# A change to a kernel

A Trainium2 kernel in raw Bass. Each change is traced through the code before it is run; then its result is given, and at the end why.

## The kernel

This version passes the check below. Parts that the changes do not touch are left out, as marked.

~~~python
from contextlib import ExitStack
import concourse.bass as bass
from concourse import mybir
F32 = mybir.dt.float32
F32R = mybir.dt.float32r
BF16 = mybir.dt.bfloat16
I32 = mybir.dt.int32
I16 = mybir.dt.int16
ALU = mybir.AluOpType
ACT = mybir.ActivationFunctionType
AX = mybir.AxisListType
P = 128
LN_EPS = 1e-5
PI = 3.141592653589793
Y0 = (1.0 / (4.0 * PI)) ** 0.5
Y1 = (3.0 / (4.0 * PI)) ** 0.5
REC = 32
C_ONE, C_CUT, C_DIR, C_DST, C_OWN = 20, 21, 22, 25, 26
NF = C_ONE + 1
M_SCALED, M_SA, M_SB, M_VA, M_ALL = 0, 1, 2, 3, 6
N_SUMS = 8
def plan(n_nodes, n_edges):
    nb = -(-n_nodes // P)
    gt = 4
    gsz = gt * P
    groups = (n_edges + nb * (gsz - 1)) // gsz
    groups += 1 - groups % 2
    ep = max(k for k in range(1, P + 1) if n_edges % k == 0)
    return nb, gt, gsz, groups, ep, n_edges // ep
def over_groups(engine, groups, body):
    body(0, 0)
    body(1, 1)
    with engine.Fori(0, (groups - 5) // 2, 1) as i:
        body(2 * i + 2, 0)
        body(2 * i + 3, 1)
    body(groups - 3, 0)
    body(groups - 2, 1)
    body(groups - 1, 0)
def gnn_resnorm(nc, x, src, dst, edge_f, edge_r, edge_w, ws_self, ws_neigh, bs,
                w_in_s, w_in_v, wf1, bf1, w_f2, bf2, w1_s, w1_v, w2_s, w2_v, out):
    N, D = x.shape
    E = src.shape[0]
    LAYERS = ws_self.shape[0]
    C = w_in_s.shape[0]
    K = D // P
    NB, GT, GSZ, G, EP, ET = plan(N, E)
    T = G * GT
    NP = NB * P
    TAIL = N - (NB - 1) * P
    SH = GSZ.bit_length() - 1
    SLICES = [(s, min(s + 512, NP)) for s in range(0, NP, 512)]
    ST = 5
    assert C == P and D == 4 * P and ET % (2 * ST) == 0 and GSZ == 1 << SH and LAYERS == 3
    slots = nc.dram_tensor("edge_slots", (P * T, REC), F32, kind="Internal").ap()
    table = nc.dram_tensor("node_rows", (NP, D), F32, kind="Internal").ap()
    with ExitStack() as ctx:
        def sb(name, shape, dt=F32):
            return ctx.enter_context(nc.sbuf_tensor(name, shape, dt))
        def sem(name):
            return ctx.enter_context(nc.semaphore(name))
        def at(offset, name, shape, dt=F32):
            return nc.alloc_sbuf_tensor_at(name, shape, dt, offset=offset)
        ps = ctx.enter_context(nc.psum_tensor("ps", [P, 8, 512], F32))
        psf = ps[:, :, :].rearrange("p b n -> p (b n)")
        bias = sb("bias", [P, D])
        WIN = sb("WIN", [P, 2, P])
# ... lines 67 to 69 left out
        tmp = sb("tmp", [P, 2, 2, D])
        bf_raw = tmp[0:3, 0, 0, :]
        bf_perm = tmp[0:3, 0, 1, :].rearrange("p (j f) -> p j f", j=4)
        bf_rest = tmp[0:3, 1, :, :]
        ones3 = sb("ones3", [3, P], BF16)
        sel3 = sb("sel3", [3, 3])
        ident = sb("ident", [P, P])
        lower = sb("lower", [P, P])
        ones = sb("ones", [P, P])
        half = sb("half", [P, 1])
        iota_n = sb("iota_n", [P, NP], I16)
        iota_g = sb("iota_g", [1, G, NB])
        dst_f = sb("dst_f", [P, T])
        own_f = sb("own_f", [P, T])
        dst_idx = sb("dst_idx", [P, T], I32)
        blocks_before = sb("blocks_before", [1, G])
        group_block = sb("group_block", [1, G], I32)
        pair_block = sb("pair_block", [1, G], I32)
        inv_deg = sb("inv_deg", [P, NB])
# ... lines 89 to 92 left out
        small = sb("small", [P, 10, NB])
        degree_row = sb("degree_row", [1, 1])
        many = sb("many", [1, 1], I32)
# ... lines 96 to 98 left out
        R_AT = -(-nc.sbuf_base // 64) * 64
        R_HT = R_AT + 4 * NB * NP
        R_G = R_HT + 8 * K * NP
        R_WS = R_G + 8 * NB * D
        R_WN = R_WS + 8 * K * D
        R_RAW = R_WN + 8 * K * D
        assert R_RAW + 4 * K * D + 4 * ET <= nc.sbuf_usable_end, (R_RAW + 4 * K * D + 4 * ET, nc.sbuf_usable_end)
        AT = at(R_AT, "AT", [P, NB * NP])
        AT_r = at(R_AT, "AT_r", [P, NB, NP], F32R)
        HT = at(R_HT, "HT", [P, 2, K, NP], F32R)
        GN = at(R_G, "GN", [P, 2, NB, D], F32R)
# ... lines 110 to 119 left out
        E_rec = srt[:, 4 * n_buckets:4 * n_buckets + ET * REC]
# ... lines 121 to 131 left out
        place_f = ht[:, 11 * ET:12 * ET]
        place_i = ht[:, 12 * ET:13 * ET].bitcast(I32)
        place_lo = ht[:, 13 * ET:14 * ET].bitcast(I32)
        place_hi = ht[:, 14 * ET:15 * ET].bitcast(I32)
        norm = ht[:, 15 * ET:18 * ET]
        SHARE = T // 2
        share = at(R_WS, "share", [P, SHARE * REC])
        oh_dst = at(R_WN, "oh_dst", [P, 4, NP], BF16)
        oh_own = at(R_WN + 8 * NP, "oh_own", [P, 4, P], BF16)
        deg_part = at(R_WN, "deg_part", [P, NP])[:, :]
        NC = 1024
        counts_sb = x_in[:, :, :].rearrange("p u n -> p (u n)")
        X = at(R_WN, "X", [P, NB, D])
        XT = at(R_HT + 4 * K * NP, "XT", [P, K, NP])
        TAB = at(R_AT + 4 * K * NP, "TAB", [P, K, NP])
        NA = N_SUMS * P
        agg = at(R_AT, "agg", [P, NB * NA])
        o = R_AT + 4 * NB * NA
        WF = at(o, "WF", [P, 2, 4, P], F32R)
# ... lines 151 to 186 left out
        assert half_agg == K * NP
        agg_t = at(R_HT, "agg_t", [P, 2, 8, P])
        sv = at(R_HT + 8192, "sv", [P, 2, 4, P])
        s_tmp = at(R_HT + 12288, "s_tmp", [P, 2, 3, P])
        s = {name: sem(name) for name in (
            "edges_loaded", "x_loaded_0", "x_loaded_1", "x_loaded_2", "x_loaded_3", "weights_loaded",
            "edge_weights_loaded", "raw_loaded", "bias_loaded", "w_hi", "w_split", "pads_written",
            "consts_made", "zeroed", "sort_step", "counts_ready", "blocks_known", "totals_ready", "edge_copied", "norm_sq",
            "norm_ready", "staged", "scattered_0", "scattered_1", "rec_loaded", "rec_split",
            "one_hots", "tile_summed", "block_added", "counts_copied", "counts_added", "deg_part", "deg_ready", "inv_ready",
            "max_ready", "max_turned", "many_ready", "at_ready", "h_turned", "ht_hi", "ht_done", "g_ready", "g_hi",
            "g_done", "dense_ready", "dense_step", "h_ready", "z_ready", "x_turned", "xt_copied", "var_ready", "std_ready", "x1_ready", "table_ready", "table_copied",
            "table_written", "prep", "staged_f", "f_turned", "ft_copied", "hid_ready",
            "hid_abs", "hid_exp", "hid_ln", "hid_done", "w_ready", "msg_ready", "dot_step", "dot_begun", "act_turns", "hid_full", "hid_hi", "vb_hi", "vb_lo", "rec_hi",
            "va_ready", "edges_summed", "agg_added", "agg_zeroed", "filter_prep", "idx_copied",
            "turns", "agg_turned", "agg_copied", "s_ready", "s_step", "v_copied", "sv_ready", "o_ready",
            "z_step", "out_ready", "written")}
        gathered = [[sem(f"gathered_{h}_{k}") for k in range(GT)] for h in range(2)]
        block = ctx.enter_context(nc.Block())
        def atleast(eng, semaphore, value):
            if not isinstance(value, int) or value > 0:
                eng.wait_ge(semaphore, value)
        class Chain:
            def __init__(self, eng, semaphore):
                self.eng, self.semaphore, self.n = eng, semaphore, 0
            def __call__(self, instruction):
                instruction.then_inc(self.semaphore, 1)
                self.n += 1
                self.eng.wait_ge(self.semaphore, self.n)
        PREPARED = 11
        SORTED = 24
        HALVES = ET // ST
        @block.sync
        def _(sp):
            sp.dma_start(dst_i, dst.rearrange("(p t) -> p t", p=EP)).then_inc(s["edges_loaded"], 16)
            sp.dma_start(src_i, src.rearrange("(p t) -> p t", p=EP)).then_inc(s["edges_loaded"], 16)
            sp.dma_start(r_raw, edge_r.rearrange("(p t) c -> p (t c)", p=EP)).then_inc(s["edges_loaded"], 16)
            sp.dma_start(w_raw, edge_w.rearrange("(p t) -> p t", p=EP)).then_inc(s["edges_loaded"], 16)
            sp.dma_start(f_raw, edge_f.rearrange("(p t) c -> p (t c)", p=EP)).then_inc(s["edges_loaded"], 16)
            sp.dma_start(raw[:, :, :], ws_neigh[0, :, :].rearrange("(k p) n -> p k n", p=P)).then_inc(s["raw_loaded"], 16)
            def load_x(b, load):
                n = P if b < NB - 1 else TAIL
                sp.dma_start(x_in[0:n, load % 4, :], x[b * P:b * P + n, :]).then_inc(s[f"x_loaded_{load % 4}"], 16)
            for b in range(4):
                load_x(b, b)
            sp.wait_ge(s["zeroed"], 2)
            slot_rows = slots.rearrange("(p t) c -> p (t c)", p=P)
            n = T // 4 * REC
            for i in range(4):
                sp.dma_start(slot_rows[:, i * n:(i + 1) * n], pads[:, :]).then_inc(s["pads_written"], 16)
            sp.wait_ge(s["zeroed"], 3)
            for buf, w in ((WIN[:, 0, :], w_in_s), (WIN[:, 1, :], w_in_v), *((wf1_raw[q:q + NF - 1, :], wf1) for q in range(0, P, 32)),
                           *((wf1_raw[q + NF - 1:q + NF, :], bf1.rearrange("(a f) -> a f", a=1))
# ... lines 240 to 246 left out
            sp.dma_start(raw[:, :, :], ws_self[0, :, :].rearrange("(k p) n -> p k n", p=P)).then_inc(s["raw_loaded"], 16)
            sp.wait_ge(s["scattered_0"], 16 * ST * (HALVES // 2))
            sp.wait_ge(s["scattered_1"], 16 * ST * (HALVES // 2))
            for i in range(2):
                sp.wait_ge(s["rec_split"], 2 * i)
                sp.dma_start(share[:, :], slot_rows[:, i * SHARE * REC:(i + 1) * SHARE * REC]).then_inc(s["rec_loaded"], 16)
            with sp.Fori(0, LAYERS - 1, 1) as i:
                for u, w in ((0, ws_neigh), (1, ws_self)):
# ... lines 255 to 257 left out
                sp.wait_ge(s["dense_step"], 2 * NB * i + 2 * NB)
                sp.dma_start(bias[:, :], bs[bass.ds(i + 1, 1), :].to_broadcast([P, D])).then_inc(s["bias_loaded"], 16)
            for b in range(4):
                load_x(b, NB + b)
# ... lines 262 to 311 left out
            def add_counts(g, h):
                pool.wait_ge(s["counts_copied"], g + 1)
                atleast(pool, s["counts_added"], g)
                pool.sem_inc(s["turns"], 1)
                b = nc.gpsimd.value_load(group_block[0:1, bass.ds(g, 1)], min_val=0, max_val=NB - 1)
                a = AT[:, bass.ds(b * NP, NC)]
                pool.tensor_tensor(a, a, counts_sb[:, h * NC:(h + 1) * NC], ALU.add).then_inc(s["counts_added"], 1)
            over_groups(pool, G, add_counts)
            pool.wait_ge(s["rec_split"], 5)
            def copy_index(g, h):
                atleast(pool, s["msg_ready"], 16 * (g - 1))
                pool.tensor_copy(gather_idx[:, h, :], dst_idx[:, bass.ds(g * GT, GT)]).then_inc(s["idx_copied"], 1)
                pool.wait_ge(s["idx_copied"], g + 1)
                pool.sem_inc(s["turns"], 1)
            def gather(h, k):
                pool.indirect_dma_start(
                    out=rows[:, h, k, :], out_offset=None, in_=table[:, :],
                    in_offset=bass.IndirectOffsetOnAxis(ap=gather_idx[:, h, k:k + 1], axis=0),
                ).then_inc(gathered[h][k], 16)
# ... lines 331 to 347 left out
            def split_features(g):
                pool.tensor_tensor(rec_f[:, :, 2:4, 0:NF],
                                   rec[:, bass.ds(g * GT * REC, GT * REC)].rearrange("p (k u c) -> p k u c", u=1, c=REC)
                                   [:, :, :, 0:NF].to_broadcast([P, GT, 2, NF]),
                                   rec_hi[:, :, :].rearrange("p k (u c) -> p k u c", u=1).bitcast(F32)
                                   .to_broadcast([P, GT, 2, NF]), ALU.subtract).then_inc(s["staged_f"], 1)
            def split_hidden(g, h):
                pool.wait_ge(s["hid_hi"], g + 1)
                pool.tensor_tensor(hid[:, h, 1, :], h_full, hid[:, h, 0, :].bitcast(F32), ALU.subtract
                                   ).then_inc(s["hid_done"], 1)
# ... lines 358 to 371 left out
        def _(act):
            act.preload_act_table_set("natural_log_exp_and_others")
            er = E_rec.rearrange("p (t c) -> p t c", c=REC)
            act.wait_ge(s["edges_loaded"], 80)
            act.activation(er[:, :, C_DST], dst_i, ACT.Copy).then_inc(s["edge_copied"], 1)
            act.activation(er[:, :, C_CUT], w_raw, ACT.Copy).then_inc(s["edge_copied"], 1)
            act.activation(er[:, :, 0:20], f_raw.rearrange("p (t c) -> p t c", c=20), ACT.Copy).then_inc(s["edge_copied"], 1)
            act.wait_ge(s["norm_sq"], 1)
            act.activation(norm[:, 0:ET], norm[:, ET:2 * ET], ACT.Sqrt).then_inc(s["norm_ready"], 1)
            act.preload_act_table_set("natural_log_exp_and_others")
            def w_hi(w, n):
                act.wait_ge(s["raw_loaded"], 16 * (n + 1))
                act.activation(w[:, 0, :, :], raw[:, :, :], ACT.Copy).then_inc(s["w_hi"], 1)
            def ht_hi(b, done):
                act.wait_ge(s["h_turned"], done + 1)
                act.activation(HT[:, 0, :, b * P:(b + 1) * P], ps[:, b % 2, :].rearrange("p (k n) -> p k n", k=K),
                               ACT.Copy).then_inc(s["ht_hi"], 1)
            def g_hi(b, done):
                act.wait_ge(s["g_ready"], done + 1)
                act.activation(GN[:, 0, b, :], ps[:, 2 + b % 2, :], ACT.Copy).then_inc(s["g_hi"], 1)
            w_hi(Wn, 0)
            act.wait_ge(s["sort_step"], SORTED)
            for b in range(NB):
                ht_hi(b, b)
                g_hi(b, b)
            def copy_counts(g, h):
                act.wait_ge(s["tile_summed"], GT * (g + 1))
                atleast(act, s["counts_added"], g - 1)
                act.activation(counts_sb[:, h * NC:(h + 1) * NC], psf[:, 1536 * h:1536 * h + NC], ACT.Copy
                               ).then_inc(s["counts_copied"], 1)
            act.wait_ge(s["rec_split"], 5)
            w_hi(Ws, 1)
            over_groups(act, G, copy_counts)
            act.wait_ge(s["deg_ready"], 1)
            with act.Fori(0, LAYERS - 1, 1) as i:
                w_hi(Wn, 2 * i + 2)
                for b in range(NB):
                    act.wait_ge(s["dense_step"], 2 * NB * i + 2 * b + 2)
                    act.activation(tmp[:, b % 2, 0, :], tmp[:, b % 2, 1, :], ACT.Relu).then_inc(s["h_ready"], 1)
                    if b >= 1:
                        ht_hi(b - 1, NB * i + NB + b - 1)
                ht_hi(NB - 1, NB * i + 2 * NB - 1)
                w_hi(Ws, 2 * i + 3)
# ... lines 415 to 419 left out
            def stage_features(g):
                atleast(act, s["f_turned"], g)
                atleast(act, s["staged_f"], g)
                act.activation(rec_hi[:, :, :],
                               rec[:, bass.ds(g * GT * REC, GT * REC)].rearrange("p (k c) -> p k c", c=REC)[:, :, 0:NF],
                               ACT.Copy).then_inc(s["rec_hi"], 1)
                act.wait_ge(s["rec_hi"], 2 * g + 1)
                act.activation(rec_f[:, :, 0:2, 0:NF], rec_hi[:, :, :].rearrange("p k (u c) -> p k u c", u=1)
                               .bitcast(F32).to_broadcast([P, GT, 2, NF]), ACT.Copy).then_inc(s["rec_hi"], 1)
            for b in range(NB + 1):
                if b < NB:
                    act.wait_ge(s["x_turned"], b + 1)
                    act.activation(XT[:, :, b * P:(b + 1) * P], ps[:, b % 2, :].rearrange("p (k n) -> p k n", k=K),
                                   ACT.Copy).then_inc(s["xt_copied"], 1)
                if b == NB:
                    act.wait_ge(s["edge_weights_loaded"], 16 * 7)
# ... lines 436 to 442 left out
            def copy_features(g):
                act.wait_ge(s["f_turned"], g + 1)
                atleast(act, s["hid_ready"], g)
                act.activation(f_t, ps[:, 0, :], ACT.Copy).then_inc(s["ft_copied"], 1)
            def hid_1(g):
                act.wait_ge(s["hid_ready"], g + 1)
                act.activation(h_abs, ps[:, 1, :].rearrange("p (u f) -> p u f", f=P), ACT.Abs).then_inc(s["hid_abs"], 1)
                act.wait_ge(s["hid_abs"], g + 1)
                act.activation(h_exp.rearrange("p (u f) -> p u f", f=P), h_abs, ACT.Exp, scale=-1.0).then_inc(s["hid_exp"], 1)
            def hid_2(g):
                act.wait_ge(s["hid_exp"], g + 1)
                act.activation(h_ln, h_exp, ACT.Ln, bias=half[:, :], scale=0.5).then_inc(s["hid_ln"], 1)
            def hid_hi(g, h):
                act.wait_ge(s["hid_full"], g + 1)
                atleast(act, s["w_ready"], GT * (g - 1))
                act.activation(hid[:, h, 0, :], h_full, ACT.Copy).then_inc(s["hid_hi"], 1)
            def gathered_all(g, h):
                return 16 * (g // 2 + 1) if isinstance(g, int) else 8 * g + (16 if h == 0 else 8)
            def begin_dot(g, h, k):
                n = g * GT + k
                act.wait_ge(gathered[h][k], gathered_all(g, h))
                act.sem_inc(s["act_turns"], 1)
                act.activation(dots[:, k, 0, :], rows[:, h, k, P:2 * P], ACT.Copy,
                               scale=rec[:, bass.ds(n * REC + C_DIR, 1)]).then_inc(s["dot_begun"], 1)
            def direct(g, h, k):
                n = g * GT + k
                act.wait_ge(s["msg_ready"], 4 * n + 2)
                act.activation(vb_hi[:, k, :, :], vb[:, k, :, :], ACT.Copy).then_inc(s["vb_hi"], 1)
                for i in range(3):
                    act.activation(msg[:, k, M_VA + i, :], msg[:, k, M_SCALED, :], ACT.Copy,
                                   scale=rec[:, bass.ds(n * REC + C_DIR + i, 1)]).then_inc(s["va_ready"], 1)
            def group(g, h):
                left = G - 1 - g if isinstance(g, int) else G
# ... lines 476 to 505 left out
            def copy_agg(b):
                act.wait_ge(s["agg_turned"], b + 1)
                if b >= 2:
                    act.wait_ge(s["s_ready"], b - 1)
                for u in range(2):
                    act.activation(agg_t[:, b % 2, 4 * u:4 * u + 4, :],
                                   ps[:, u, :].rearrange("p (m n) -> p m n", m=4), ACT.Copy).then_inc(s["agg_copied"], 1)
            copy_agg(0)
            for b in range(NB):
# ... lines 515 to 521 left out
                act.activation(s_tmp[:, b % 2, 0, :], pb[:, 0, :], ACT.Abs).then_inc(s["s_step"], 1)
                act.activation(sv[:, b % 2, 1:4, :], pb[:, 1:4, :], ACT.Copy).then_inc(s["v_copied"], 1)
                act.wait_ge(s["s_step"], 3 * b + 1)
                act.activation(s_tmp[:, b % 2, 1, :], s_tmp[:, b % 2, 0, :], ACT.Exp, scale=-1.0).then_inc(s["s_step"], 1)
# ... lines 526 to 529 left out
            act.activation(rstd[:, 1, :], rstd[:, 0, :], ACT.Sqrt).then_inc(s["std_ready"], 1)
        @block.vector
        def _(dve):
            v = nc.vector
            v.memset(pads[:, :], 0.0).then_inc(s["zeroed"], 1)
            dve.wait_ge(s["zeroed"], 1)
            v.memset(pads[:, :].rearrange("p (t c) -> p t c", c=REC)[:, :, C_OWN], -1.0).then_inc(s["zeroed"], 1)
            v.memset(wf1_raw[:, :], 0.0).then_inc(s["zeroed"], 1)
            v.memset(ones[:, :], 1.0).then_inc(s["zeroed"], 1)
            v.memset(half[:, :], 0.5).then_inc(s["zeroed"], 1)
            v.memset(ones3[:, :], 1.0).then_inc(s["zeroed"], 1)
            v.memset(bucket_end[:, 0:1], 0.0).then_inc(s["zeroed"], 1)
            er = E_rec.rearrange("p (t c) -> p t c", c=REC)
            v.memset(er[:, :, C_ONE], 1.0).then_inc(s["zeroed"], 1)
            v.memset(er[:, :, C_OWN + 1:REC], 0.0).then_inc(s["zeroed"], 1)
            step = Chain(dve, s["sort_step"])
            step(v.memset(all_ones, 1.0))
            dve.wait_ge(s["edges_loaded"], 80)
            dve.wait_ge(s["consts_made"], 1)
            step(v.tensor_scalar(blk_i, src_i, 7, None, ALU.arith_shift_right))
            step(v.tensor_copy(blk_f, blk_i))
            step(v.scalar_tensor_tensor(out=er[:, :, C_OWN], in0=blk_f, scalar=-float(P), in1=src_i,
                                        op0=ALU.mult, op1=ALU.add))
            pbt = lambda a: a.rearrange("p (b t) -> p b t", b=NB)
            step(v.tensor_tensor(pbt(in_bucket), blk_f.rearrange("p (a t) -> p a t", a=1).to_broadcast([EP, NB, ET]),
                                 pbt(bucket), ALU.is_equal))
            step(v.tensor_tensor_scan(running, all_ones, in_bucket, 0.0, ALU.mult, ALU.add))
            dve.wait_ge(s["zeroed"], 7)
            step(v.tensor_copy(bucket_end[:, 1:NB + 1], pbt(running)[:, :, ET - 1]))
            counts = small[0:EP, 0, :]
            v.tensor_tensor(counts, bucket_end[:, 1:NB + 1], bucket_end[:, 0:NB], ALU.subtract).then_inc(s["counts_ready"], 1)
            r3 = lambda a: a.rearrange("p (t c) -> p t c", c=3)
            step(v.tensor_tensor(r_sq, r_raw, r_raw, ALU.mult))
            v.tensor_reduce(norm[:, ET:2 * ET], r3(r_sq), axis=AX.X, op=ALU.add).then_inc(s["norm_sq"], 1)
            dve.wait_ge(s["totals_ready"], 1)
            g_i, g_s = small[:, 1, :].bitcast(I32), small[:, 2, :].bitcast(I32)
            g_f, g_end, g_start = small[:, 3, :], small[:, 4, :], small[:, 5, :]
# ... lines 567 to 581 left out
            step(v.tensor_scalar(place_lo, place_i, P - 1, None, ALU.bitwise_and))
            step(v.tensor_scalar(place_hi, place_i, 7, None, ALU.arith_shift_right))
            step(v.scalar_tensor_tensor(out=row_i, in0=place_lo, scalar=float(T), in1=place_hi,
                                        op0=ALU.mult, op1=ALU.add))
            dve.wait_ge(s["norm_ready"], 1)
            step(v.reciprocal(norm[:, 2 * ET:3 * ET], norm[:, 0:ET]))
            step(v.tensor_tensor(er[:, :, C_DIR:C_DIR + 3], r3(r_raw),
                                 norm[:, 2 * ET:3 * ET].rearrange("p (t a) -> p t a", a=1).to_broadcast([EP, ET, 3]), ALU.mult))
            dve.wait_ge(s["edge_copied"], 3)
            dve.wait_ge(s["zeroed"], 9)
            assert step.n == SORTED
            def w_lo(w, n):
                dve.wait_ge(s["w_hi"], n + 1)
                v.tensor_tensor(w[:, 1, :, :], raw[:, :, :], w[:, 0, :, :].bitcast(F32), ALU.subtract).then_inc(s["w_split"], 1)
            def ht_lo(b, u, done):
                dve.wait_ge(s["ht_hi"], done + 1)
                v.tensor_tensor(HT[:, 1, :, bass.ds(b * P, P)], ps[:, u, :].rearrange("p (k n) -> p k n", k=K),
                                HT[:, 0, :, bass.ds(b * P, P)].bitcast(F32), ALU.subtract).then_inc(s["ht_done"], 1)
            def g_lo(b, u, done):
                dve.wait_ge(s["g_hi"], done + 1)
                v.tensor_tensor(GN[:, 1, bass.ds(b, 1), :], ps[:, 2 + u:3 + u, :],
                                GN[:, 0, bass.ds(b, 1), :].bitcast(F32), ALU.subtract).then_inc(s["g_done"], 1)
            def stage_edges(i, h):
                atleast(dve, s[f"scattered_{h}"], 16 * ST * i)
                v.tensor_copy(stage[:, h, :, :].rearrange("p k c -> p (k c)"),
                              E_rec[:, bass.ds((i * 2 + h) * (ST * REC), ST * REC)]).then_inc(s["staged"], 1)
                v.tensor_copy(stage_idx[:, h, :], row_i[:, bass.ds((i * 2 + h) * ST, ST)]).then_inc(s["staged"], 1)
            stage_edges(0, 0)
            stage_edges(0, 1)
            w_lo(Wn, 0)
            with v.Fori(0, NB // 2, 1) as i:
                for h in range(2):
                    stage_edges(i + 1, h)
                    ht_lo(2 * i + h, h, 2 * i + h)
                    g_lo(2 * i + h, h, 2 * i + h)
            with v.Fori(NB // 2 + 1, HALVES // 2, 1) as i:
                for h in range(2):
                    stage_edges(i, h)
            dve.wait_ge(s["consts_made"], 9)
            step(v.tensor_tensor(iota_g[:, :, :], iota_g[:, :, :],
                                 g_end[0:1, :].rearrange("p (a b) -> p a b", a=1).to_broadcast([1, G, NB]), ALU.is_ge))
            step(v.tensor_reduce(blocks_before[:, :], iota_g[:, :, :], axis=AX.X, op=ALU.add))
            v.tensor_scalar(group_block[:, :], blocks_before[:, :], float(NB - 1), None, ALU.min).then_inc(s["blocks_known"], 1)
            dve.wait_ge(s["blocks_known"], 1)
            assert NB <= 16
            step(v.scalar_tensor_tensor(out=pair_block[:, 0:G - 1], in0=group_block[:, 1:G], scalar=16.0,
                                        in1=group_block[:, 0:G - 1], op0=ALU.mult, op1=ALU.add))
            dve.wait_ge(s["scattered_0"], 16 * ST * (HALVES // 2))
            dve.wait_ge(s["scattered_1"], 16 * ST * (HALVES // 2))
            v.memset(AT[:, :], 0.0).then_inc(s["prep"], 1)
            sh = share[:, :].rearrange("p (t c) -> p t c", c=REC)
            for i in range(2):
                dve.wait_ge(s["rec_loaded"], 16 * (i + 1))
                v.tensor_copy(dst_f[:, i * SHARE:(i + 1) * SHARE], sh[:, :, C_DST]).then_inc(s["rec_split"], 1)
                v.tensor_copy(own_f[:, i * SHARE:(i + 1) * SHARE], sh[:, :, C_OWN]).then_inc(s["rec_split"], 1)
            dve.wait_ge(s["rec_split"], 4)
            v.tensor_copy(dst_idx[:, :], dst_f[:, :]).then_inc(s["rec_split"], 1)
            dve.wait_ge(s["prep"], 1)
            w_lo(Ws, 1)
            dve.wait_ge(s["g_ready"], NB)
            def one_hots(g):
                for k in range(GT):
                    t = g * GT + k
                    atleast(dve, s["tile_summed"], t - 3)
                    v.tensor_scalar(oh_dst[:, k % 4, :], iota_n[:, :], dst_f[:, bass.ds(t, 1)], None,
                                    ALU.is_equal).then_inc(s["one_hots"], 1)
                    v.tensor_scalar(oh_own[:, k % 4, :], iota_n[:, 0:P], own_f[:, bass.ds(t, 1)], None,
                                    ALU.is_equal).then_inc(s["one_hots"], 1)
            def add_block(g, h):
                dve.wait_ge(s["tile_summed"], GT * (g + 1))
                atleast(dve, s["block_added"], g)
                b = v.value_load(group_block[0:1, bass.ds(g, 1)], min_val=0, max_val=NB - 1)
                a = AT[:, bass.ds(b * NP + NC, NP - NC)]
                v.tensor_tensor(a, a, psf[:, 1536 * h + NC:1536 * h + NP], ALU.add).then_inc(s["block_added"], 1)
            def count_group(g, h):
                one_hots(g)
                if not (isinstance(g, int) and g == 0):
                    add_block(g - 1, 1 - h)
            over_groups(v, G, count_group)
            add_block(G - 1, (G - 1) % 2)
            dve.wait_ge(s["block_added"], G)
            dve.wait_ge(s["counts_added"], G)
            v.tensor_reduce(deg_part, AT[:, :].rearrange("p (j n) -> p n j", j=NB), axis=AX.X, op=ALU.add
                            ).then_inc(s["deg_part"], 1)
            dve.wait_ge(s["deg_ready"], 1)
            step(v.tensor_scalar(small[:, 8, :], ps[:, 7, 0:NB], 1.0, None, ALU.max))
            v.reciprocal(inv_deg[:, :], small[:, 8, :]).then_inc(s["inv_ready"], 1)
            v.tensor_reduce(small[:, 9, 0:1], small[:, 8, :], axis=AX.X, op=ALU.max).then_inc(s["max_ready"], 1)
            dve.wait_ge(s["max_turned"], 1)
            step(v.tensor_reduce(degree_row[:, :], ps[0:1, 6, 0:P], axis=AX.X, op=ALU.max))
            v.tensor_scalar(many[:, :], degree_row[:, :], 4096.0, None, ALU.is_gt).then_inc(s["many_ready"], 1)
            dve.wait_ge(s["many_ready"], 1)
            too_many = v.value_load(many[0:1, 0:1], min_val=0, max_val=1)
            with v.If(too_many):
                dve.sem_inc(s["at_ready"], 1)
            with v.Else():
                v.tensor_copy(AT_r[:, :, :].rearrange("p j n -> p (j n)"), AT[:, :]).then_inc(s["at_ready"], 1)
            dve.wait_ge(s["inv_ready"], 1)
            def combine(l, b):
                dve.wait_ge(s["bias_loaded"], 16 * l + 16)
                dve.wait_ge(s["dense_ready"], l * NB + b + 1)
                pd = 4 + 2 * (b % 2)
                v.scalar_tensor_tensor(out=tmp[:, b % 2, 0, :], in0=ps[:, pd + 1, :], scalar=inv_deg[:, b:b + 1],
                                       in1=bias[:, :], op0=ALU.mult, op1=ALU.add).then_inc(s["dense_step"], 1)
                dve.wait_ge(s["dense_step"], l * (2 * NB) + 2 * b + 1)
                v.tensor_tensor(tmp[:, b % 2, 1, :], tmp[:, b % 2, 0, :], ps[:, pd, :], ALU.add).then_inc(s["dense_step"], 1)
            dve.wait_ge(s["weights_loaded"], 160)
            c = C ** -0.5
            v.tensor_scalar(WIN[:, :, :], WIN[:, :, :], c, None, ALU.mult).then_inc(s["prep"], 1)
            with v.Fori(0, LAYERS - 1, 1) as i:
                w_lo(Wn, 2 * i + 2)
                for b in range(NB):
                    dve.wait_ge(s["h_turned"], NB * i + NB + b - 1 if b >= 2 else NB * i + NB)
                    combine(i, b)
                    if b >= 1:
# ... lines 697 to 702 left out
            for b in range(NB):
# ... lines 704 to 706 left out
                dve.wait_ge(s[f"x_loaded_{load % 4}"], 16 * (load // 4 + 1))
                v.tensor_tensor(X[:, b, :], x_in[:, load % 4, :], tmp[:, b % 2, 1, :], ALU.add).then_inc(s["z_ready"], 1)
                dve.wait_ge(s["z_ready"], b + 1)
                step(v.bn_stats(stats[:, b, :], X[:, b, :]))
                step(v.bn_aggr(mv[:, b, :], stats[:, b, :]))
            v.tensor_scalar(rstd[:, 0, :], mv[:, :, 1], LN_EPS, None, ALU.add).then_inc(s["var_ready"], 1)
            dve.wait_ge(s["std_ready"], 1)
            step(v.reciprocal(rstd[:, 2, :], rstd[:, 1, :]))
# ... lines 715 to 729 left out
            for j, (lo, u, scale) in enumerate(((2 * P, 0, Y1), (0, 0, Y0), (0, 1, Y1 * k3), (2 * P, 1, Y0))):
                v.tensor_scalar(wf2[:, j, :], pair(wf2_raw, lo)[:, u, :], scale, None, ALU.mult).then_inc(s["prep"], 1)
                step(v.tensor_scalar(bf_perm[:, j, :], pair(bf_raw, lo)[:, u, :], scale, None, ALU.mult))
            bfp = bf_perm.rearrange("p j f -> p (j f)")
# ... lines 734 to 748 left out
            def finish_hidden(g):
                dve.wait_ge(s["hid_ln"], g + 1)
                atleast(dve, s["hid_hi"], g)
                atleast(dve, s["hid_done"], g)
                v.scalar_tensor_tensor(out=h_full, in0=ps[:, 1, :], scalar=0.0, in1=h_ln,
                                       op0=ALU.max, op1=ALU.add).then_inc(s["hid_full"], 1)
# ... lines 755 to 759 left out
            def messages(g, h, k):
# ... lines 761 to 779 left out
                v.scalar_tensor_tensor(out=dots[:, k, 2, :], in0=r[:, 3, :], scalar=y(2), in1=dots[:, k, 1, :],
                                       op0=ALU.mult, op1=ALU.add).then_inc(s["dot_step"], 1)
                v.tensor_scalar(hot[:, k, :], iota_n[:, 0:P], rec[:, bass.ds(n * REC + C_OWN, 1)], None,
                                ALU.is_equal).then_inc(s["msg_ready"], 1)
                dve.wait_ge(s["dot_step"], 2 * n + 2)
                v.scalar_tensor_tensor(out=msg[:, k, M_SB, :], in0=dots[:, k, 2, :], scalar=cutoff, in1=w[:, 2, :],
                                       op0=ALU.mult, op1=ALU.mult).then_inc(s["msg_ready"], 1)
            two = {}
            def add_sums(g, h):
                dve.wait_ge(s["edges_summed"], GT * (g + 1))
                atleast(dve, s["agg_added"], g)
                if isinstance(g, int):
                    b = v.value_load(group_block[0:1, g:g + 1], min_val=0, max_val=NB - 1)
                elif h == 1:
                    two["blocks"] = v.value_load(pair_block[0:1, bass.ds(g, 1)], min_val=0, max_val=17 * (NB - 1))
                    b = (two["blocks"] & 15).with_bounds(min_val=0, max_val=NB - 1)
                else:
                    b = (two["blocks"] >> 4).with_bounds(min_val=0, max_val=NB - 1)
                a = agg[:, bass.ds(b * NA, NA)]
                v.tensor_tensor(a, a, psf[:, (4 + 2 * h) * 512:(6 + 2 * h) * 512], ALU.add).then_inc(s["agg_added"], 1)
            def edge_group(g, h):
                is_first = isinstance(g, int) and g == 0
                is_last = isinstance(g, int) and g == G - 1
                messages(g, h, 0)
                messages(g, h, 1)
                if not is_last:
                    finish_hidden(g + 1)
                messages(g, h, 2)
                if not is_first:
                    add_sums(g - 1, 1 - h)
                messages(g, h, 3)
            over_groups(v, G, edge_group)
            add_sums(G - 1, (G - 1) % 2)
            def softplus(b):
                dve.wait_ge(s["s_step"], 3 * b + 3)
                dve.wait_ge(s["v_copied"], b + 1)
                if b >= 2:
                    dve.wait_ge(s["o_ready"], b - 1)
                v.scalar_tensor_tensor(out=sv[:, b % 2, 0, :], in0=ps[:, 2 + b % 2, 0:P], scalar=0.0,
                                       in1=s_tmp[:, b % 2, 2, :], op0=ALU.max, op1=ALU.add).then_inc(s["sv_ready"], 1)
            def residual(b):
                dve.wait_ge(s["o_ready"], b + 1)
                po = ps[:, 4 + b % 2, :]
                n = b * 4
                v.tensor_tensor(X[:, b, 0:P], X[:, b, 0:P], po[:, 0:P], ALU.add).then_inc(s["z_step"], 1)
                xv = X[:, b, P:].rearrange("p (f i) -> p i f", i=3)
                v.tensor_tensor(xv, xv, po[:, P:].rearrange("p (i f) -> p i f", i=3), ALU.add).then_inc(s["z_step"], 1)
                dve.wait_ge(s["z_step"], n + 2)
                v.bn_stats(stats[:, b, :], X[:, b, :]).then_inc(s["z_step"], 1)
                dve.wait_ge(s["z_step"], n + 3)
                v.bn_aggr(mv[:, b, :], stats[:, b, :]).then_inc(s["z_step"], 1)
# ... lines 831 to 835 left out
            dve.wait_ge(s["z_step"], 4 * NB)
            v.tensor_scalar(rstd[:, 0, :], mv[:, :, 1], LN_EPS, None, ALU.add).then_inc(s["var_ready"], 1)
            dve.wait_ge(s["std_ready"], 2)
            step(v.reciprocal(rstd[:, 2, :], rstd[:, 1, :]))
            for b in range(NB):
                v.tensor_scalar(X[:, b, :], X[:, b, :], mv[:, b, 0:1], rstd[:, 2, b:b + 1], ALU.subtract, ALU.mult
                                ).then_inc(s["out_ready"], 1)
        @block.tensor
        def _(pe):
            mm = nc.tensor.matmul
            pe.wait_ge(s["consts_made"], 7)
            pe.wait_ge(s["zeroed"], 6)
            pe.wait_ge(s["counts_ready"], 1)
            counts = small[0:EP, 0, :]
            mm(ps[0:EP, 7, 0:NB], lower[0:EP, 0:EP], counts, start=True, stop=True)
            mm(ps[:, 7, 16:16 + NB], ones[0:EP, :], counts, start=True, stop=True).then_inc(s["totals_ready"], 1)
            def turn(source, b, ready):
                for f, a in enumerate(source):
                    last = nc.tensor.transpose(ps[:, b % 2, f * P:(f + 1) * P], a, ident[:, :])
                last.then_inc(s[ready], 1)
            split = ((0, 0), (0, 1), (1, 0))
            def rows_times(bank, b, w):
                for j, (x_part, w_part) in enumerate(split):
                    for f in range(K):
                        last = mm(ps[:, bank, :], HT[:, x_part, f, b * P:(b + 1) * P], w[:, w_part, f, :],
                                  start=(j == 0 and f == 0), stop=(j == 2 and f == K - 1))
                return last
            def times_neighbours(b, done):
                pe.wait_ge(s["ht_done"], done + 1)
                atleast(pe, s["g_done"], done - 1)
                rows_times(2 + b % 2, b, Wn).then_inc(s["g_ready"], 1)
            pe.wait_ge(s["w_split"], 1)
            for b in range(NB + 1):
                if b < NB:
                    pe.wait_ge(s[f"x_loaded_{b % 4}"], 16 * (b // 4 + 1))
                    atleast(pe, s["ht_done"], b - 1)
                    turn([x_in[:, b % 4, f * P:(f + 1) * P] for f in range(K)], b, "h_turned")
                if b >= 1:
                    times_neighbours(b - 1, b - 1)
            pe.wait_ge(s["g_done"], NB)
            def count_group(g, h):
                atleast(pe, s["block_added"], g - 1)
                atleast(pe, s["counts_copied"], g - 1)
                for k in range(GT):
                    pe.wait_ge(s["one_hots"], 2 * GT * g + 2 * k + 2)
                    for a, z in SLICES:
                        last = mm(psf[:, 1536 * h + a:1536 * h + z], oh_own[:, k % 4, :], oh_dst[:, k % 4, a:z],
                                  start=(k == 0), stop=(k == GT - 1))
                    last.then_inc(s["tile_summed"], 1)
            over_groups(pe, G, count_group)
            pe.wait_ge(s["deg_part"], 1)
            for b in range(NB):
                last = mm(ps[:, 7, b:b + 1], deg_part[:, b * P:(b + 1) * P], ones[:, 0:1], start=True, stop=True)
            last.then_inc(s["deg_ready"], 1)
            pe.wait_ge(s["max_ready"], 1)
            nc.tensor.transpose(ps[0:1, 6, 0:P], small[:, 9, 0:1], ident[:, :]).then_inc(s["max_turned"], 1)
            pe.wait_ge(s["many_ready"], 1)
            pe.wait_ge(s["at_ready"], 1)
            pe.wait_ge(s["inv_ready"], 1)
            too_many = nc.tensor.value_load(many[0:1, 0:1], min_val=0, max_val=1)
            a_t = AT[:, :].rearrange("p (j n) -> p j n", j=NB)
            def mean_block(bank, b):
                with nc.tensor.If(too_many):
                    for part in range(2):
                        for j in range(NB):
                            mm(ps[:, bank, :], a_t[:, j, b * P:(b + 1) * P], GN[:, part, j, :].bitcast(F32),
                               start=(part == 0 and j == 0), stop=(part == 1 and j == NB - 1))
                with nc.tensor.Else():
                    for part in range(2):
                        for j in range(NB):
                            mm(ps[:, bank, :], AT_r[:, j, b * P:(b + 1) * P], GN[:, part, j, :],
                               start=(part == 0 and j == 0), stop=(part == 1 and j == NB - 1))
            def dense_block(l, b):
                pe.wait_ge(s["dense_step"], l * (2 * NB) + (2 * b - 2 if b >= 2 else 0))
                mean_block(5 + 2 * (b % 2), b)
                rows_times(4 + 2 * (b % 2), b, Ws).then_inc(s["dense_ready"], 1)
            pe.wait_ge(s["w_split"], 2)
            with pe.Fori(0, LAYERS - 1, 1) as i:
                def turn_relu(b):
                    pe.wait_ge(s["h_ready"], NB * i + b + 1)
                    pe.wait_ge(s["ht_done"], NB * i + NB + b - 1)
                    turn([tmp[:, b % 2, 0, f * P:(f + 1) * P] for f in range(K)], b, "h_turned")
# ... lines 918 to 932 left out
            for b in range(NB + 1):
# ... lines 934 to 937 left out
                if b >= 1:
# ... lines 939 to 941 left out
                    for f in range(K):
                        last = mm(ps[:, 2 + q % 2, f * P:(f + 1) * P], XT[:, f, q * P:(q + 1) * P],
                                  WIN[:, min(f, 1), :], start=True, stop=True)
                    last.then_inc(s["table_ready"], 1)
            def turn_features(g):
                pe.wait_ge(s["rec_hi"], 2 * g + 2)
                pe.wait_ge(s["staged_f"], g + 1)
                atleast(pe, s["ft_copied"], g)
                for k in range(GT):
                    last = nc.tensor.transpose(ps[:, 0, k * P:(k + 1) * P],
                                               rec_f[:, k, :, :].rearrange("p u c -> p (u c)"), ident[:, :])
                last.then_inc(s["f_turned"], 1)
            def hidden(g):
                pe.wait_ge(s["ft_copied"], g + 1)
                atleast(pe, s["hid_full"], g)
                mm(ps[:, 1, :], WF1[:, :], f_t, start=True, stop=True).then_inc(s["hid_ready"], 1)
            def weights(g, h, k):
                if k == 0:
                    pe.wait_ge(s["hid_done"], g + 1)
                mm(ps[:, 2 + k % 2, :], ones3[:, :], bf3[:, :], start=True, stop=False)
                for j, (h_part, w_part) in enumerate(split):
                    last = mm(ps[:, 2 + k % 2, :], hid[:, h, h_part, k * P:(k + 1) * P], WF[:, w_part, :, :],
                              start=False, stop=(j == 2))
                last.then_inc(s["w_ready"], 1)
# ... lines 966 to 1009 left out
            def turn_agg(b):
                if b >= 1:
                    pe.wait_ge(s["agg_copied"], 2 * b)
                for m in range(8):
                    last = nc.tensor.transpose(ps[:, m // 4, (m % 4) * P:(m % 4 + 1) * P], ag[:, b, m, :], ident[:, :])
                last.then_inc(s["agg_turned"], 1)
            def mix(b):
                pe.wait_ge(s["agg_copied"], 2 * b + 2)
                if b >= 2:
                    pe.wait_ge(s["sv_ready"], b - 1)
                a = agg_t[:, b % 2, :, :]
                pb = ps[:, 2 + b % 2, :]
                mm(pb[:, 0:P], W1[:, 0, 0, :], a[:, 0, :], start=True, stop=False)
                mm(pb[:, 0:P], W1[:, 0, 1, :], a[:, 1, :], start=False, stop=True)
                mm(pb[:, P:], W1[:, 1, 0, :], a[:, 2:5, :], start=True, stop=False)
                mm(pb[:, P:], W1[:, 1, 1, :], a[:, 5:8, :], start=False, stop=True).then_inc(s["s_ready"], 1)
            def project(b):
                pe.wait_ge(s["sv_ready"], b + 1)
                if b >= 2:
                    pe.wait_ge(s["z_step"], 4 * (b - 1))
                for m in range(4):
                    last = mm(ps[:, 4 + b % 2, m * P:(m + 1) * P], sv[:, b % 2, m, :], W2[:, min(m, 1), :],
                              start=True, stop=True)
                last.then_inc(s["o_ready"], 1)
# ... lines 1034 to 1041 left out
INS = ("x", "src", "dst", "edge_attr_20", "edge_attr_3", "edge_weight",
# ... lines 1043 to 1045 left out
def kernel(**inputs):
# ... lines 1047 to 1051 left out
    for name in INS:
        a = np.ascontiguousarray(inputs[name])
        arrays[f"in_{name}"] = a
        args.append(nc.dram_tensor(f"in_{name}", a.shape, mybir.dt.from_np(a.dtype), kind="ExternalInput").ap())
    shape = inputs["x"].shape
    out = nc.dram_tensor("out", shape, F32, kind="ExternalOutput").ap()
# ... lines 1058 to 1061 left out
~~~

## The check

Each version is built for the chip and then run in the instruction-level simulator with its race detector on. The run must end, and the outputs must be finite and agree with the reference within bounds. A version can fail by a data race, a semaphore race, a deadlock, NaN or inf, wrong values, a read of memory that it has not written, or a refusal by the build. The simulator fills memory that was never written with NaN and refuses most reads of bytes that still belong to an earlier tile.

## Change 1, to the kernel above

~~~diff
--- before.py
+++ after.py
@@ -76,6 +76,7 @@
         ident = sb("ident", [P, P])
         lower = sb("lower", [P, P])
         ones = sb("ones", [P, P])
+        ones_bf = sb("ones_bf", [P, 1], BF16)
         half = sb("half", [P, 1])
         iota_n = sb("iota_n", [P, NP], I16)
         iota_g = sb("iota_g", [1, G, NB])
@@ -138,7 +139,9 @@
         share = at(R_WS, "share", [P, SHARE * REC])
         oh_dst = at(R_WN, "oh_dst", [P, 4, NP], BF16)
         oh_own = at(R_WN + 8 * NP, "oh_own", [P, 4, P], BF16)
-        deg_part = at(R_WN, "deg_part", [P, NP])[:, :]
+        DH = 5
+        deg_hots = at(R_WN, "deg_hots", [EP, DH, NP], BF16)
+        degrees = tmp[0:1, :, :, :].rearrange("p a b d -> p (a b d)")[:, 0:NP]
         NC = 1024
         counts_sb = x_in[:, :, :].rearrange("p u n -> p (u n)")
         X = at(R_WN, "X", [P, NB, D])
@@ -193,7 +196,7 @@
             "edge_weights_loaded", "raw_loaded", "bias_loaded", "w_hi", "w_split", "pads_written",
             "consts_made", "zeroed", "sort_step", "counts_ready", "blocks_known", "totals_ready", "edge_copied", "norm_sq",
             "norm_ready", "staged", "scattered_0", "scattered_1", "rec_loaded", "rec_split",
-            "one_hots", "tile_summed", "block_added", "counts_copied", "counts_added", "deg_part", "deg_ready", "inv_ready",
+            "one_hots", "tile_summed", "block_added", "counts_copied", "counts_added", "deg_hots", "deg_summed", "deg_copied", "deg_ready", "inv_ready",
             "max_ready", "max_turned", "many_ready", "at_ready", "h_turned", "ht_hi", "ht_done", "g_ready", "g_hi",
             "g_done", "dense_ready", "dense_step", "h_ready", "z_ready", "x_turned", "xt_copied", "var_ready", "std_ready", "x1_ready", "table_ready", "table_copied",
             "table_written", "prep", "staged_f", "f_turned", "ft_copied", "hid_ready",
@@ -394,6 +397,8 @@
             for b in range(NB):
                 ht_hi(b, b)
                 g_hi(b, b)
+            act.wait_ge(s["deg_summed"], ET)
+            act.activation(degrees, psf[0:1, 2048:2048 + NP], ACT.Copy).then_inc(s["deg_copied"], 1)
             def copy_counts(g, h):
                 act.wait_ge(s["tile_summed"], GT * (g + 1))
                 atleast(act, s["counts_added"], g - 1)
@@ -402,7 +407,7 @@
             act.wait_ge(s["rec_split"], 5)
             w_hi(Ws, 1)
             over_groups(act, G, copy_counts)
-            act.wait_ge(s["deg_ready"], 1)
+            act.wait_ge(s["tile_summed"], T)
             with act.Fori(0, LAYERS - 1, 1) as i:
                 w_hi(Wn, 2 * i + 2)
                 for b in range(NB):
@@ -536,6 +541,7 @@
             v.memset(pads[:, :].rearrange("p (t c) -> p t c", c=REC)[:, :, C_OWN], -1.0).then_inc(s["zeroed"], 1)
             v.memset(wf1_raw[:, :], 0.0).then_inc(s["zeroed"], 1)
             v.memset(ones[:, :], 1.0).then_inc(s["zeroed"], 1)
+            v.memset(ones_bf[:, :], 1.0).then_inc(s["zeroed"], 1)
             v.memset(half[:, :], 0.5).then_inc(s["zeroed"], 1)
             v.memset(ones3[:, :], 1.0).then_inc(s["zeroed"], 1)
             v.memset(bucket_end[:, 0:1], 0.0).then_inc(s["zeroed"], 1)
@@ -554,7 +560,7 @@
             step(v.tensor_tensor(pbt(in_bucket), blk_f.rearrange("p (a t) -> p a t", a=1).to_broadcast([EP, NB, ET]),
                                  pbt(bucket), ALU.is_equal))
             step(v.tensor_tensor_scan(running, all_ones, in_bucket, 0.0, ALU.mult, ALU.add))
-            dve.wait_ge(s["zeroed"], 7)
+            dve.wait_ge(s["zeroed"], 8)
             step(v.tensor_copy(bucket_end[:, 1:NB + 1], pbt(running)[:, :, ET - 1]))
             counts = small[0:EP, 0, :]
             v.tensor_tensor(counts, bucket_end[:, 1:NB + 1], bucket_end[:, 0:NB], ALU.subtract).then_inc(s["counts_ready"], 1)
@@ -588,7 +594,7 @@
             step(v.tensor_tensor(er[:, :, C_DIR:C_DIR + 3], r3(r_raw),
                                  norm[:, 2 * ET:3 * ET].rearrange("p (t a) -> p t a", a=1).to_broadcast([EP, ET, 3]), ALU.mult))
             dve.wait_ge(s["edge_copied"], 3)
-            dve.wait_ge(s["zeroed"], 9)
+            dve.wait_ge(s["zeroed"], 10)
             assert step.n == SORTED
             def w_lo(w, n):
                 dve.wait_ge(s["w_hi"], n + 1)
@@ -614,10 +620,32 @@
                     stage_edges(i + 1, h)
                     ht_lo(2 * i + h, h, 2 * i + h)
                     g_lo(2 * i + h, h, 2 * i + h)
-            with v.Fori(NB // 2 + 1, HALVES // 2, 1) as i:
+            dve.wait_ge(s["g_ready"], NB)
+            dve.wait_ge(s["consts_made"], 9)
+            left = HALVES // 2 - NB // 2 - 1
+            PER = ET // left // DH * DH
+            def degree_hots(t, k):
+                atleast(dve, s["deg_summed"], t - DH + 1)
+                v.tensor_scalar(deg_hots[:, k % DH, :], iota_n[0:EP, :], E_rec[:, bass.ds(t * REC + C_DST, 1)], None,
+                                ALU.is_equal).then_inc(s["deg_hots"], 1)
+            stage_edges(NB // 2 + 1, 0)
+            stage_edges(NB // 2 + 1, 1)
+            for k in range(PER):
+                degree_hots(k, k)
+            with v.Fori(1, left, 1) as i:
                 for h in range(2):
-                    stage_edges(i, h)
-            dve.wait_ge(s["consts_made"], 9)
+                    stage_edges(i + NB // 2 + 1, h)
+                    for k in range(h * (PER // 2), PER // 2 if h == 0 else PER):
+                        degree_hots(i * PER + k, k)
+            for k in range(left * PER, ET):
+                degree_hots(k, k)
+            dve.wait_ge(s["deg_ready"], 1)
+            step(v.tensor_scalar(small[:, 8, :], ps[:, 7, 0:NB], 1.0, None, ALU.max))
+            v.reciprocal(inv_deg[:, :], small[:, 8, :]).then_inc(s["inv_ready"], 1)
+            v.tensor_reduce(small[:, 9, 0:1], small[:, 8, :], axis=AX.X, op=ALU.max).then_inc(s["max_ready"], 1)
+            dve.wait_ge(s["max_turned"], 1)
+            step(v.tensor_reduce(degree_row[:, :], ps[0:1, 6, 0:P], axis=AX.X, op=ALU.max))
+            v.tensor_scalar(many[:, :], degree_row[:, :], 4096.0, None, ALU.is_gt).then_inc(s["many_ready"], 1)
             step(v.tensor_tensor(iota_g[:, :, :], iota_g[:, :, :],
                                  g_end[0:1, :].rearrange("p (a b) -> p a b", a=1).to_broadcast([1, G, NB]), ALU.is_ge))
             step(v.tensor_reduce(blocks_before[:, :], iota_g[:, :, :], axis=AX.X, op=ALU.add))
@@ -661,15 +689,6 @@
             add_block(G - 1, (G - 1) % 2)
             dve.wait_ge(s["block_added"], G)
             dve.wait_ge(s["counts_added"], G)
-            v.tensor_reduce(deg_part, AT[:, :].rearrange("p (j n) -> p n j", j=NB), axis=AX.X, op=ALU.add
-                            ).then_inc(s["deg_part"], 1)
-            dve.wait_ge(s["deg_ready"], 1)
-            step(v.tensor_scalar(small[:, 8, :], ps[:, 7, 0:NB], 1.0, None, ALU.max))
-            v.reciprocal(inv_deg[:, :], small[:, 8, :]).then_inc(s["inv_ready"], 1)
-            v.tensor_reduce(small[:, 9, 0:1], small[:, 8, :], axis=AX.X, op=ALU.max).then_inc(s["max_ready"], 1)
-            dve.wait_ge(s["max_turned"], 1)
-            step(v.tensor_reduce(degree_row[:, :], ps[0:1, 6, 0:P], axis=AX.X, op=ALU.max))
-            v.tensor_scalar(many[:, :], degree_row[:, :], 4096.0, None, ALU.is_gt).then_inc(s["many_ready"], 1)
             dve.wait_ge(s["many_ready"], 1)
             too_many = v.value_load(many[0:1, 0:1], min_val=0, max_val=1)
             with v.If(too_many):
@@ -844,7 +863,7 @@
         def _(pe):
             mm = nc.tensor.matmul
             pe.wait_ge(s["consts_made"], 7)
-            pe.wait_ge(s["zeroed"], 6)
+            pe.wait_ge(s["zeroed"], 7)
             pe.wait_ge(s["counts_ready"], 1)
             counts = small[0:EP, 0, :]
             mm(ps[0:EP, 7, 0:NB], lower[0:EP, 0:EP], counts, start=True, stop=True)
@@ -872,6 +891,24 @@
                     turn([x_in[:, b % 4, f * P:(f + 1) * P] for f in range(K)], b, "h_turned")
                 if b >= 1:
                     times_neighbours(b - 1, b - 1)
+            def sum_degrees(t, k, first, last):
+                pe.wait_ge(s["deg_hots"], t + 1)
+                for a, z in SLICES:
+                    done = mm(psf[0:1, 2048 + a:2048 + z], ones_bf[0:EP, 0:1], deg_hots[:, k, a:z], start=first, stop=last)
+                done.then_inc(s["deg_summed"], 1)
+            for k in range(DH):
+                sum_degrees(k, k, k == 0, False)
+            with pe.Fori(1, ET // DH - 1, 1) as i:
+                for k in range(DH):
+                    sum_degrees(i * DH + k, k, False, False)
+            for k in range(DH):
+                sum_degrees(ET - DH + k, k, False, k == DH - 1)
+            pe.wait_ge(s["deg_copied"], 1)
+            for b in range(NB):
+                last = mm(ps[:, 7, b:b + 1], degrees[:, b * P:(b + 1) * P], ones[0:1, 0:1], start=True, stop=True)
+            last.then_inc(s["deg_ready"], 1)
+            pe.wait_ge(s["max_ready"], 1)
+            nc.tensor.transpose(ps[0:1, 6, 0:P], small[:, 9, 0:1], ident[:, :]).then_inc(s["max_turned"], 1)
             pe.wait_ge(s["g_done"], NB)
             def count_group(g, h):
                 atleast(pe, s["block_added"], g - 1)
@@ -883,15 +920,8 @@
                                   start=(k == 0), stop=(k == GT - 1))
                     last.then_inc(s["tile_summed"], 1)
             over_groups(pe, G, count_group)
-            pe.wait_ge(s["deg_part"], 1)
-            for b in range(NB):
-                last = mm(ps[:, 7, b:b + 1], deg_part[:, b * P:(b + 1) * P], ones[:, 0:1], start=True, stop=True)
-            last.then_inc(s["deg_ready"], 1)
-            pe.wait_ge(s["max_ready"], 1)
-            nc.tensor.transpose(ps[0:1, 6, 0:P], small[:, 9, 0:1], ident[:, :]).then_inc(s["max_turned"], 1)
             pe.wait_ge(s["many_ready"], 1)
             pe.wait_ge(s["at_ready"], 1)
-            pe.wait_ge(s["inv_ready"], 1)
             too_many = nc.tensor.value_load(many[0:1, 0:1], min_val=0, max_val=1)
             a_t = AT[:, :].rearrange("p (j n) -> p j n", j=NB)
             def mean_block(bank, b):
~~~

### Trace

1. The diff in order.
   - `ones_bf` is a new [P,1] BF16 buffer.
   - `deg_part` at `R_WN` gives way to `deg_hots` [EP,5,NP] BF16 at `R_WN`, and `degrees` is a one-partition view of `tmp`.
   - Semaphore `deg_part` is replaced by `deg_hots`, `deg_summed` and `deg_copied`.
   - ACT copies banks 4 and up into `degrees`; its wait on `deg_ready` becomes `tile_summed >= T`.
   - DVE gets one more `zeroed` memset; its waits become 8 and 10.
   - The staging loop is re-based, one-hots are interleaved, and the `inv_deg`/`many` block moves ahead of the group table.
   - The old block after the adds is removed.
   - PE's `zeroed` wait becomes 7. `sum_degrees`, the turn into bank 7 and the max transpose are added before the counting. The old copies and the `inv_ready` wait go.

2. `zeroed` in order: pads 1, C_OWN 2, `wf1_raw` 3, `ones` 4, `ones_bf` 5, `half` 6, `ones3` 7, `bucket_end` 8, C_ONE 9, tail 10. DVE's 8 covers `bucket_end` and 10 covers both record fills. PE's 7 covers `ones`, `ones_bf` and `ones3`. SP's 2 and 3 precede the insertion. The counts agree.

3. Does the new loop stage the same edges? Before, `Fori(NB // 2 + 1, HALVES // 2)`. Now `stage_edges(NB // 2 + 1, ...)` is static, then i from 1 to left-1 stages NB//2+2 up to NB//2+left = HALVES//2-1. The set and order are the same. N and E are not printed; NB=10 and ET=160 serve as an illustration. Then HALVES=32, left=10, PER=160//10//5*5=15. The static trip makes t=0..14, i=1 makes 15..29 (h=0: k 0..6, h=1: k 7..14), i=9 makes 135..149, and the tail makes 150..159. Every t occurs once. In general left < ET/10, so PER is at least 10.

4. Do the slots agree? DVE uses `k % DH` with t = i*PER+k, and PER is a multiple of 5, so the slot is t mod 5. In the tail the slot is t mod 5 directly. PE uses slot k for t=i*5+k: first 0..4, then i=1..30 gives 5..154, then 155..159 with `ET - DH + k`; ET is a multiple of 10 by the assert. Reuse of a slot at t waits for `deg_summed >= t - 4`, which is the completion of t-5. At t=15 that is 11, meaning t=10 is done. PE waits `deg_hots >= t + 1`. The increment sits on the last slice's matmul, and the Trainium skill's TensorE page has matmuls complete in program order. Both directions close.

5. Is `R_WN` free for `deg_hots`? PE reads Wn from there until `g_ready` = NB, and DVE now waits `dve.wait_ge(s["g_ready"], NB)` first. DVE's own `w_lo(Wn, 0)` write is covered through `w_split`, PE, `g_ready`. The edge records and `row_i` cannot lie there, because Wn is already filled while they are being staged. Size is 10*NP bytes, 12800 at NP=1280, against 8*K*D=16384. `oh_dst` over it is written after DVE waits `deg_ready`, which PE raises after every summing matmul. Closed.

6. Are the one-hot operands written? `E_rec` column C_DST comes from ACT, and DVE waits `edge_copied` 3. `iota_n` is covered by `consts_made` 9. That wait now stands before the rest of the staging. Could Pool raise 9 only after the scatters, making a cycle? Pool's constant-making lines are left out; nothing printed shows such an order. `AT`'s memset, which may overlay the records, comes after all one-hots on DVE, and its path passes `deg_ready`, so the reads are complete.

7. PSUM of the sums. Slices start at 2048, 2560 and 3072, each at its own bank start (4, 5, 6). Start is given only at t=0 per bank and no other matmul enters those banks until `deg_copied`. One group per bank, so the `has_written` rule on the Trainium skill's PSUM page is kept. Operands [EP,1] and at most [EP,512] are both BF16 on partition 0 upward; the output is one partition. Zeros and ones are exact and the sum is fp32. ACT reads after `deg_summed >= ET`; PE next writes banks 6 and 7, and later 4 and 5, after `deg_copied`. No two engines meet there.

8. Is `degrees` safe in `tmp`? ACT writes partition 0, NP values in 2048. PE reads it after `deg_copied`, as [1,P] fp32 against `ones[0:1, 0:1]`, giving out [P,1] in bank 7. The `bf_raw` loads are not visible, but `weights_loaded` reaches 160 with the two WIN loads and eight wf1/bf1 loads, so bf belongs to the other set. The loading line is left out. DVE's `combine` writes `tmp` after having passed `max_turned`, later than PE's read.

9. Bank 7 and the moved block. The early totals there are read in DVE's sorting chain before any `deg_hots` increment, so PE's new write follows. Repeated start in one bank clears bits and not data. DVE waits `deg_ready`, the reads of `small` row 8 follow `step`, and the transpose waits `max_ready`. Bank 6 is read by DVE before its first `one_hots` let PE begin counting; count groups end at 1536+NP, 2816 in the illustration, which is bank 5. `g_end` is row 4, untouched by rows 8 and 9.

10. The removed waits. PE no longer waits `deg_part` after counting; do AT and banks 5 and 7 remain guarded? `at_ready` is incremented in either branch only after `block_added >= G` and `counts_added >= G`, and ACT's copies precede the latter. `inv_ready`'s bank-7 read was completed by `step` before `max_ready`. ACT's `w_hi(Wn, 2)` overwrites the one-hots; `tile_summed >= T` = G*GT means every read is done, and the DVE writes preceded those reads. Closed.

11. Is there a cycle? PE reaches `sum_degrees` after the NB blocks, which need only DVE's and ACT's first loops. ACT has then left its loop and waits `deg_summed`; DVE alternates with PE. Staging also waits on scatters, which Pool drives from `staged`. PE's later `max_ready` needs `deg_ready`, raised before it. No printed wait points backward.

12. Values: the old sum over AT's own-node rows and blocks counted edges per destination. The new sum counts C_DST equal to n over all EP*ET edges, the same number; pads never enter. `inv_deg` and `many` keep their formulas.

13. Weighing: no fault is found. The riskiest new access is `deg_hots` over Wn, closed by the `g_ready` wait and, at its end, by `deg_ready`. The remaining doubt is the unprinted place where Pool raises `consts_made` to 9, and registers in the 15-fold loop body. The forecast is a pass.

Verdict before the run: it passes the check (chance of passing: 85 in 100).

### Result

The version passed the check.

## Why change 1 passed

A near version failed with a data race:

~~~text
RaceCondition: Single-core race (core 0)
READ(iota_n) without proper synchronization with prior op WRITE(iota_n) which is Pool instruction #14, but this READ is only synchronized with Pool instructions through #12.
Prior Instruction I-257 :  PL Iota out=[dt.int16@iota_n_set:[[1280, 128], [1, 1280]]] pattern=[[1, 1280]] base=0 channel_multiplier=0  update:S[consts_made]++1
[cut]
~~~

From that version to this one:

~~~diff
--- before.py
+++ after.py
@@ -622,4 +622,5 @@
                     g_lo(2 * i + h, h, 2 * i + h)
             dve.wait_ge(s["g_ready"], NB)
+            dve.wait_ge(s["consts_made"], 9)
             left = HALVES // 2 - NB // 2 - 1
             PER = ET // left // DH * DH
@@ -646,5 +647,4 @@
             step(v.tensor_reduce(degree_row[:, :], ps[0:1, 6, 0:P], axis=AX.X, op=ALU.max))
             v.tensor_scalar(many[:, :], degree_row[:, :], 4096.0, None, ALU.is_gt).then_inc(s["many_ready"], 1)
-            dve.wait_ge(s["consts_made"], 9)
             step(v.tensor_tensor(iota_g[:, :, :], iota_g[:, :, :],
                                  g_end[0:1, :].rearrange("p (a b) -> p a b", a=1).to_broadcast([1, G, NB]), ALU.is_ge))
~~~

The change moves DVE's first printed read of `iota_n` much earlier. Before the change it stood in `one_hots`, behind `dve.wait_ge(s["consts_made"], 9)`. `degree_hots` now reads `iota_n[0:EP, :]` during staging, where DVE itself had printed only a wait for `consts_made` 1. This version puts the wait for 9 directly after `dve.wait_ge(s["g_ready"], NB)`, ahead of every `degree_hots`, and it also still precedes the use of `iota_g`.

The near version left that wait after the `many` instruction, behind all the one-hots. Its message names the write: Pool's Iota I-257, `iota_n`, counted as Pool instruction #14, while the READ was ordered only through #12. The reader is not printed; it is likely the first `degree_hots`. `g_ready` implies PE's wait for `consts_made` 7, which did not reach #14.

The deciding rule comes from the message together with the code: a cross-engine read must be synchronized with the writer's engine through the writing instruction itself, here Pool's #14 and not only #12. The lines in Pool that raise `consts_made` are left out, but the pass shows that 9 covers the Iota in the simulator. No run on the chip is shown.

Other new risks are closed by printed waits: `g_ready` before `deg_hots` overlays Wn, `t - DH + 1` for slot reuse, and `deg_copied` before banks 4 to 6 are reused.

The trace in hindsight. The forecast was right. Step 6 decided it: it names `consts_made` 9 for `iota_n` and its place before the one-hots. Step 13 ranked `deg_hots` over Wn as riskiest instead, though the near version broke on `iota_n`.

Step 11 is false in "which need only DVE's and ACT's first loops": those PE blocks also wait on `w_split` 1, from `w_lo(Wn, 0)` before DVE's loop, and on `x_loaded_*` from the x loads. Its "ACT has then left its loop" is not guaranteed either: PE's last block waits for `ht_done` NB and `g_done` NB-2, so ACT may still have its last `g_hi` copy to make. This closes no cycle, because that copy needs only `g_ready`, which PE's matmuls raise without waiting for the new sums.

Steps 6, 8, 9 and 11 rested partly on left-out lines: Pool's constants, the bias load, the early reading of bank 7, and the scatters. The result settles step 6's cycle question and step 13's register doubt for this build. The message confirms `NP` = 1280; `ET` = 160 stays an illustration.

To carry over. When new work that reads a constant made by another engine is moved ahead of the wait that used to cover it, check that the wait for that constant's own increment moves ahead of the first new read; an indirect order through a third engine may stop at an earlier count.
